# A change to a kernel

A Trainium2 kernel in raw Bass. Each change is traced through the code before it is run; then its result is given, and at the end why.

## The inputs

From the reference program:

~~~python
kernel_name = 'mk_decoder_postln_d1_seqx_r8_51ae5a'
~~~

The reference program's inputs, by name, type and shape:

~~~text
x: float32 [16, 128, 256]
ctx_512: float32 [16, 128, 64]
L0_attn_W_to_kv: float32 [64, 256]
L0_attn_W_compress: float32 [32, 64]
L0_attn_ln_gamma: float32 [32]
L0_attn_ln_beta: float32 [32]
L0_attn_W_q_comp: float32 [32, 32]
L0_attn_W_kv_comp: float32 [64, 32]
L0_attn_W_comp2lat: float32 [64, 32]
L0_attn_W_out_res: float32 [256, 64]
L0_attn_b_out_res: float32 [256]
L0_xattn_Wq: float32 [256, 256]
L0_xattn_Wkv_expand: float32 [512, 64]
L0_xattn_Wout: float32 [256, 256]
L0_ffn_rw1: float32 [256, 128]
L0_ffn_rw2: float32 [128, 8]
L0_ffn_w1: float32 [8, 256, 1024]
L0_ffn_b1: float32 [8, 1024]
L0_ffn_w2: float32 [8, 1024, 256]
L0_ffn_b2: float32 [8, 256]
~~~

## The kernel

This version passes the check below. Parts that the changes do not touch are left out, as marked.

~~~python
from contextlib import ExitStack
import numpy as np
import concourse.bass as bass
from concourse import mybir
from concourse.alu_op_type import AluOpType as ALU
ACT = mybir.ActivationFunctionType
AX = mybir.AxisListType
F32 = mybir.dt.float32
BF16 = mybir.dt.bfloat16
F16 = mybir.dt.float16
I32 = mybir.dt.int32
P = 128
B = 16
D = 256
DC = D // P
LAT = 64
CMP = 32
NS = P // CMP
NG = B // NS
H = 16
HD = D // H
HC = H // NS
E = 8
I = 1024
IC = I // P
TOP = 2
EPS = 1e-5
NEG = -1e30
SW = 2 * P
ST = SW // P
SLOT_BLOCKS = B * P * TOP // SW + E
SLOTS = SLOT_BLOCKS * SW
WARM = (0, 0, 0, 0, 0, 8, 8, 0)
def rope_tables():
    inv = (np.float32(1.0) / np.float32(10000.0) ** (np.arange(0, CMP, 2, dtype=np.float32) / np.float32(CMP))).astype(np.float32)
    fr = np.arange(P, dtype=np.float32)[:, None] * inv[None, :]
    cos = np.concatenate([np.cos(fr), np.cos(fr)], 1).T
    sin = np.concatenate([-np.sin(fr), np.sin(fr)], 1).T
    return np.tile(cos, (NS, 1)).astype(np.float32), np.tile(sin, (NS, 1)).astype(np.float32)
def build(nc, a, out, debug=False):
    with ExitStack() as ctx:
        def sb(name, shape, dt=F32):
            return ctx.enter_context(nc.sbuf_tensor(name, shape, dt))
        def sem(name):
            return ctx.enter_context(nc.semaphore(name))
        bank = [ctx.enter_context(nc.psum_tensor(f"bank{i}", [P, 512], F32)) for i in range(8)]
# ... lines 47 to 50 left out
        X = sb("X", [P, B, D])
        XT = sb("XT", [P, DC, B * P])
        spare = [w1x[:, (E - 2) * 2 * DC * I:].bitcast(F32), w2x[:, (E - 2) * 2 * IC * D:].bitcast(F32)]
        taken = [0, 0]
        def early(side, shape):
            rows, n = shape[0], int(np.prod(shape[1:]))
            v = spare[side][0:rows, taken[side]:taken[side] + n]
            taken[side] += n
            return v.rearrange("p (a b) -> p a b", a=shape[1]) if len(shape) == 3 else v
# ... lines 60 to 74 left out
        ident = sb("ident", [P, P])
# ... lines 76 to 87 left out
        wk = sb("work", [P, 11 * 512])
        def work(n, w=512):
            return wk[:, n * 512:n * 512 + w]
# ... lines 91 to 104 left out
        rmax = [sb(f"rmax{i}", [P, NS]) for i in range(2)]
        rsum = sb("rsum", [P, NS])
        rinv = sb("rinv", [P, H])
        res = sb("res", [P, D])
        SB = SLOT_BLOCKS
        xhl = wk[:, 0:B * D].bitcast(BF16).rearrange("p (b h d) -> p b h d", b=B, h=2)
        hr = [wk[:, B * D:B * D + 512], wk[:, B * D + 512:B * D + 1024]]
        rw1 = sb("rw1", [P, DC, P])
        rw2 = sb("rw2", [P, E])
        b1s = sb("b1s", [P, E * IC])
        zrow = zrow32.bitcast(BF16)
        identh = sb("identh", [P, P], F16)
        trib = sb("trib", [P, P], BF16)
# ... lines 118 to 134 left out
        RING = 4
# ... lines 136 to 141 left out
        CA = XT[:, 0, 0:4 * P].rearrange("p (b k) -> p b k", b=B)
# ... lines 143 to 150 left out
        mv = sb("mv", [P, B, 2])
        rst = sb("rst", [P, B])
# ... lines 153 to 156 left out
        const = sem("const")
# ... lines 158 to 168 left out
        xs = nc.dram_tensor("x_by_slot", (SLOTS, 2 * D), BF16).ap()
        ys = nc.dram_tensor("y_by_slot", (SLOTS, D), F32).ap()
        loads_prep = [(wtokv, a["w_to_kv"]), (wcmpT, a["w_compressT"]), (wresT, a["w_resT"]), (wc2l4, a["w_c2l4"]),
                      (gamma4, a["gamma4"]), (beta4, a["beta4"]), (wbd, a["wbd"]), (cosT, a["cos"]), (sinT, a["sin"])]
        loads_att = [(wq_raw, a["wqx"].rearrange("(c p) n -> p c n", p=P)), (wk_raw, a["wkx"]), (wv_raw, a["wvx"]),
                     (wox, a["wox"].rearrange("(c p) n -> p c n", p=P))]
        HB = B // 2
        (r_x2T, r_x2Tev, r_hT, r_gelu, r_lg, r_r, r_exp, r_tot, r_cr, r_meta, r_hi, r_split, r_zero, r_scat,
         r_ca, r_caT, r_caTev, r_ld, r_b2) = [sem("r_" + n) for n in (
            "x2T", "x2Tev", "hT", "gelu", "lg", "r", "exp", "tot", "cr", "meta", "hi", "split", "zero", "scat",
            "ca", "caT", "caTev", "ld", "b2")]
        (f_turn, f_tev, f_g1, f_gelu, f_hi, f_lo, f_g2, f_yev, f_z) = [sem("f_" + n) for n in (
            "turn", "tev", "g1", "gelu", "hi", "lo", "g2", "yev", "z")]
        f_ld = [sem("f_ld0"), sem("f_ld1")]
        f_st = [sem("f_st0"), sem("f_st1")]
        n_g = [sem(f"n_gather{i}") for i in range(RING)]
# ... lines 185 to 190 left out
        def item(half, p, u):
            if p == 0:
                base = half * (2 * DC * I) + u * I
                return stage[u], w1x[:, bass.ds(base, I)], w1x[:, bass.ds(base + DC * I, I)].bitcast(F16)
            w = w2x[:, bass.ds(half * (IC * 2 * D) + u * IC * D, IC * D)].rearrange("p (c h n) -> p c h n", c=IC // 2, h=2)
            return stage[u].rearrange("p (c n) -> p c n", c=IC // 2), w[:, :, 0, :], w[:, :, 1, :].bitcast(F16)
        @block.sync
        def _(sp):
            for t, src in loads_prep[:8]:
                sp.dma_start(t[:], src).then_inc(ld_prep, 16)
            for c in range(DC):
                sp.dma_start(XT[:, c, :], a["xT"][c * P:(c + 1) * P, :]).then_inc(ld_xT, 16)
            sp.dma_start(sinT[:], a["sin"]).then_inc(ld_prep, 16)
            sp.dma_start(X[:], a["x"].rearrange("(b p) d -> p b d", p=P)).then_inc(ld_x, 16)
# ... lines 205 to 207 left out
            for t, src in ((rw1, a["rw1"].rearrange("(c p) n -> p c n", p=P)), (rw2, a["rw2"]), (b1s, a["b1"]),
                           (zsel, a["zsel"])):
                sp.dma_start(t[:], src).then_inc(r_ld, 16)
            sp.wait_ge(r_zero, 1)
            sp.dma_start(xs.rearrange("(n p) w -> p n w", p=P), zrow.unsqueeze(1).broadcast_to([P, SB * ST, 2 * D])).then_inc(r_zero, 16)
            def load_context(b):
                sp.dma_start(ctxb[:], a["ctxT"][:, bass.ts(b, P)]).then_inc(ld_ctx, 16)
            def load(b, half, p, old):
                if old != "last":
# ... lines 217 to 236 left out
            def fload(n, half, p, old):
                if old:
                    sp.wait_ge(f_turn, n - 1)
                sp.dma_start(e_xb[p].rearrange("p (r w) -> p r w", r=ST),
                             xs[bass.ts(n, SW), :].rearrange("(r p) w -> p r w", p=P)).then_inc(f_ld[p], 16)
            def fstore(n, half, p):
                sp.wait_ge(f_yev, n + 1)
                sp.dma_start(ys[bass.ts(n, SW), :].rearrange("(r p) d -> p r d", p=P),
                             e_y[p].rearrange("p (r d) -> p r d", r=ST)).then_inc(f_st[p], 16)
# ... lines 246 to 299 left out
            def finish(b):
                pool.wait_ge(x_ve, b + 1)
                pool.tensor_tensor(out=rst[:, 0:1], in0=ve[:, 0:1], in1=neg_half[:, 0:1], op=ALU.pow).then_inc(x_rs, 1)
            def context(b):
                pool.wait_ge(x_chi, b + 1)
                pool.tensor_tensor(out=ctx_lo[:], in0=ctxb[:], in1=ctx_hi[:], op=ALU.subtract).then_inc(x_clo, 1)
            def rest(b, half, p, u):
                raw, hi, lo = item(half, p, u)
                pool.wait_ge(x_hi, 2 * b + u + 1)
                pool.tensor_tensor(out=lo, in0=raw, in1=hi, op=ALU.subtract).then_inc(x_conv, 1)
            def batch(b, p, half, where):
                if where != B - 1:
                    context(b + 1)
                rest(b, half, p, 0)
                if where not in (0, 1):
                    finish(b - 2)
                rest(b, half, p, 1)
# ... lines 317 to 339 left out
            def gather(b):
                if b >= RING:
                    pool.wait_ge(n_c2, b - RING + 1)
                for k in range(TOP):
                    pool.indirect_dma_start(yb[k][b % RING], None, ys,
                                            bass.IndirectOffsetOnAxis(ap=slotI[:, k * B + b:k * B + b + 1], axis=0)).then_inc(n_g[b % RING], 16)
# ... lines 346 to 354 left out
        def _(pe):
# ... lines 356 to 383 left out
            def scores(j):
                if j >= 2:
                    pe.wait_ge(a_sub, j - 1)
                bk = bank[j % 2]
                mm(bk[:].rearrange("p (g s) -> p g s", g=NG), identb[:], maskb[:].unsqueeze(1).broadcast_to([P, NG, P]),
                   start=True, stop=False, skip_group_check=True)
                sl = slice(CMP * j, CMP * (j + 1))
                for g in range(NG):
                    last = mm(bk[:, g * P:(g + 1) * P], qr_t[sl, g * P:(g + 1) * P], kr_t[sl, g * P:(g + 1) * P],
                              start=False, stop=(g == NG - 1), skip_group_check=True)
                last.then_inc(a_s, 1)
            def turn(j):
                pe.wait_ge(a_pn, j + 1)
                if j >= 2:
                    pe.wait_ge(a_tev, j - 1)
                for g in range(NG):
                    last = nc.tensor.transpose(bank[2 + j % 2][:, g * P:(g + 1) * P], pr[j % 2][:, g * P:(g + 1) * P], ident[:])
                last.then_inc(a_t, 1)
            def mix(j):
                pe.wait_ge(a_tev, j + 1)
                for g in range(NG):
                    b = NS * g + j
                    last = mm(bank[4][CMP * j:CMP * (j + 1), g * P:(g + 1) * P], vsb[:, b * CMP:(b + 1) * CMP],
                              pT[j % 2][:, g * P:(g + 1) * P], start=True, stop=True)
                last.then_inc(a_o, 1)
# ... lines 409 to 448 left out
            def q_proj(b, part, first):
                if first:
                    pe.wait_ge(l_tev, NS * 2)
                    pe.wait_ge(x_ws, 6)
                elif part == 0:
                    pe.wait_ge(x_klo, b)
                for n in range(part * HC // 2, (part + 1) * HC // 2):
                    dst = bank[4][:, n * P:(n + 1) * P]
                    for c in range(DC):
                        hi = x1T_hi[:, c, bass.ds(b, 1), :].rearrange("p a t -> p (a t)")
                        lo = x1T_lo[:, c, bass.ds(b, 1), :].rearrange("p a t -> p (a t)")
                        w_hi, w_lo = wq_hi[:, c, n * P:(n + 1) * P], wq_lo[:, c, n * P:(n + 1) * P]
                        mm(dst, w_hi, hi, start=(c == 0), stop=False)
                        mm(dst, w_hi, lo, start=False, stop=False)
                        last = mm(dst, w_lo, hi, start=False, stop=(c == DC - 1))
                if part == 1:
                    last.then_inc(x_q, 1)
            def k_proj(b):
                pe.wait_ge(x_clo, b + 1)
                pe.wait_ge(x_qlo, b + 1)
                c_hi, c_lo = ctx_hi[:], ctx_lo[:]
                for n in range(HC):
                    dst = bank[4][:, n * P:(n + 1) * P]
                    w_hi, w_lo = wk_hi[:, n * P:(n + 1) * P], wk_lo[:, n * P:(n + 1) * P]
                    mm(dst, w_hi, c_hi, start=True, stop=False)
                    mm(dst, w_hi, c_lo, start=False, stop=False)
                    last = mm(dst, w_lo, c_hi, start=False, stop=True)
                last.then_inc(x_k, 1)
            def v_proj(b, first):
                if not first:
                    pe.wait_ge(x_vev, b)
                c_hi, c_lo = ctx_hi[:], ctx_lo[:]
                dst = bank[5][:, 0:D]
                mm(dst, c_hi, wv_hi[:], start=True, stop=False)
                mm(dst, c_hi, wv_lo[:], start=False, stop=False)
                mm(dst, c_lo, wv_hi[:], start=False, stop=True).then_inc(x_v, 1)
            def s2(b, j, p, early):
                n = 4 * b + j
                if j == 0:
                    pe.wait_ge(x_klo, b + 1)
                if not early:
                    pe.wait_ge(x_sub, n - 1)
                bk = bank[j % 2]
                mm(bk[:].rearrange("p (g s) -> p g s", g=HC), identb[:], maskb[:].unsqueeze(1).broadcast_to([P, HC, P]),
                   start=True, stop=False, skip_group_check=True)
                sl = slice(CMP * j, CMP * (j + 1))
                for c in range(HC):
                    dst, cs = bk[:, c * P:(c + 1) * P], slice(c * P, (c + 1) * P)
                    mm(dst, q_hi[p][sl, cs], k_hi[p][sl, cs], start=False, stop=False, skip_group_check=True)
                    mm(dst, q_hi[p][sl, cs], k_lo[p][sl, cs], start=False, stop=False, skip_group_check=True)
                    last = mm(dst, q_lo[p][sl, cs], k_hi[p][sl, cs], start=False, stop=(c == HC - 1), skip_group_check=True)
                last.then_inc(x_s, 1)
            def t2(b, j, early):
                n = 4 * b + j
                pe.wait_ge(x_exp, n + 1)
                if not early:
                    pe.wait_ge(x_tev, n - 1)
                for c in range(HC):
                    last = nc.tensor.transpose(bank[2 + j % 2][:, c * P:(c + 1) * P], pr[j % 2][:, c * P:(c + 1) * P], ident[:])
                last.then_inc(x_t, 1)
            def pv2(b, j, p, first):
                n = 4 * b + j
                pe.wait_ge(x_tev, n + 1)
                if j == 0:
                    pe.wait_ge(x_vev, b + 1)
                    if not first:
                        pe.wait_ge(x_on, b)
                for c in range(HC):
                    h = NS * c + j
                    dst = bank[7][:, h * (HD + 1):(h + 1) * (HD + 1)]
                    hi, lo = pT_hi[j % 2][:, c * P:(c + 1) * P], pT_lo[j % 2][:, c * P:(c + 1) * P]
                    mm(dst, hi, v_hi[p][:, h, :], start=True, stop=False)
                    mm(dst, hi, v_lo[p][:, h, :], start=False, stop=False)
                    last = mm(dst, lo, v_hi[p][:, h, :], start=False, stop=True)
                last.then_inc(x_pv, 1)
            def oT_(b, first):
                pe.wait_ge(x_on, b + 1)
                if not first:
                    pe.wait_ge(x_r, b)
                for c in range(DC):
                    last = nc.tensor.transpose(bank[6][:, c * P:(c + 1) * P], on[:, c * P:(c + 1) * P], ident[:])
                last.then_inc(x_oT, 1)
            def wo_(b, first):
                pe.wait_ge(x_oTev, b + 1)
                for c in range(DC):
                    last = mm(bank[6][:, D:2 * D], oT2[:, c * P:(c + 1) * P], wox[:, c, :], start=(c == 0), stop=(c == DC - 1))
                last.then_inc(x_wo, 1)
            def batch(b, p, where):
                first, second, last = where == 0, where == 1, where == B - 1
                s2(b, 0, p, first)
                if not first:
                    t2(b - 1, 3, False)
                    pv2(b - 1, 2, 1 - p, False)
                if not last:
                    q_proj(b + 1, 0, False)
                s2(b, 1, p, first)
                t2(b, 0, first)
                if not first:
                    pv2(b - 1, 3, 1 - p, False)
                if not last:
                    q_proj(b + 1, 1, False)
                s2(b, 2, p, False)
                t2(b, 1, first)
                if not first:
                    oT_(b - 1, second)
                pv2(b, 0, p, first)
                if not last:
                    k_proj(b + 1)
                s2(b, 3, p, False)
                t2(b, 2, False)
                pv2(b, 1, p, first)
                if not last:
                    v_proj(b + 1, False)
                if not first:
                    wo_(b - 1, second)
            q_proj(0, 0, True)
            q_proj(0, 1, True)
            k_proj(0)
            v_proj(0, True)
            batch(0, 0, 0)
            batch(1, 1, 1)
            with pe.Fori(1, HB - 1) as i:
                batch(2 * i, 0, 2)
                batch(2 * i + 1, 1, 2)
            batch(B - 2, 0, 2)
            batch(B - 1, 1, B - 1)
            t2(B - 1, 3, False)
            pv2(B - 1, 2, 1, False)
            pv2(B - 1, 3, 1, False)
            oT_(B - 1, False)
            wo_(B - 1, False)
            for g in range(NG):
                for h in range(2):
                    n = 2 * g + h
                    pe.wait_ge(x_x2, 2 * n + 2)
                    if n >= 2:
                        pe.wait_ge(r_x2Tev, n - 1)
                    for u in range(2):
                        b = 2 * n + u
                        for c in range(DC):
                            last = nc.tensor.transpose(bank[n % 2][:, (u * DC + c) * P:(u * DC + c + 1) * P],
                                                       X[:, b, c * P:(c + 1) * P], ident[:])
                    last.then_inc(r_x2T, 1)
                if g == 0:
                    pe.wait_ge(r_ld, 64)
                pe.wait_ge(r_x2Tev, 2 * g + 2)
                if g >= 2:
                    pe.wait_ge(r_gelu, g - 1)
                for c in range(DC):
                    last = mm(bank[2 + g % 2][:], rw1[:, c, :], XT[:, c, g * 512:(g + 1) * 512], start=(c == 0), stop=(c == DC - 1))
                last.then_inc(r_hT, 1)
                pe.wait_ge(r_gelu, g + 1)
                for u in range(NG):
                    b = NG * g + u
                    last = mm(bank[4][:, b * E:(b + 1) * E], hr[g % 2][:, u * P:(u + 1) * P], rw2[:], start=True, stop=True)
            last.then_inc(r_lg, 1)
            pe.wait_ge(r_tot, 1)
            pe.wait_ge(r_cr, 5)
            mm(bank[5][:, 0:3 * P], onesb[:], Mb, start=True, stop=True).then_inc(r_tot, 1)
            mm(bank[6][:, 0:P], trib[:], Mb[:, 2 * P:3 * P], start=True, stop=True).then_inc(r_tot, 1)
            pe.wait_ge(r_ca, 1)
            for q in range(4):
                last = nc.tensor.transpose(bank[7][:, q * P:(q + 1) * P], CA[:, 4 * q:4 * q + 4, :].rearrange("p b k -> p (b k)"), ident[:])
            last.then_inc(r_caT, 1)
            def turn(n, half, p, early):
                pe.wait_ge(f_ld[p], 16 * (half + 1))
                if not early:
                    pe.wait_ge(f_tev, n)
                for part in range(2):
                    dt, one = ((BF16, identb), (F16, identh))[part]
                    for c in range(DC):
                        for r in range(ST):
                            last = nc.tensor.transpose(
                                bank[6][:].bitcast(dt)[:, ((part * DC + c) * ST + r) * P:((part * DC + c) * ST + r + 1) * P],
                                e_xb[p].bitcast(dt)[:, (r * 2 + part) * D + c * P:(r * 2 + part) * D + (c + 1) * P], one[:])
                last.then_inc(f_turn, 1)
# ... lines 625 to 654 left out
            def expert(n):
                return pe.value_load(bexp[0:1, bass.ds(n, 1)], min_val=0, max_val=E - 1)
            pe.wait_ge(r_meta, 1)
            pe.wait_ge(r_caTev, 1)
            pe.wait_ge(x_conv, 2 * B)
            r_up, r_down = pe.alloc_register("expert_up"), pe.alloc_register("expert_down")
            def two(n, half, first):
                e_n = pe.snap(r_up, min_val=0, max_val=E - 1)
                e_before = pe.snap(r_down, min_val=0, max_val=E - 1)
                up(n, e_n, 1, False)
                turn(n + 1, half, 0, False)
                down(n - 1, e_before, 0, first)
                e_next = expert(n + 1)
                up(n + 1, e_next, 0, False)
                turn(n + 2, half, 1, False)
                down(n, e_n, 1, first)
                pe.reg_load(r_up, bexp[0:1, bass.ds(n + 2, 1)])
                pe.reg_mov(r_down, e_next)
# ... lines 673 to 692 left out
        def _(act):
            A = nc.scalar.activation
            act.wait_ge(p1, 4)
            A(csq, bank[3][:], ACT.Square).then_inc(s1, 1)
            act.wait_ge(p1, 5)
            A(chatT, bank[4][:], ACT.Copy).then_inc(s1, 1)
            act.wait_ge(p1, 10)
            A(vsb.rearrange("p (b d) -> p b d", d=CMP), bank[7][:].rearrange("p (b d) -> p b d", d=CMP), ACT.Copy).then_inc(s1, 1)
            def exps(j):
                act.wait_ge(a_sub, j + 1)
                if j >= 2:
                    act.wait_ge(a_t, j - 1)
                A(pr[j % 2], sc[j % 2], ACT.Exp, scale=float(CMP) ** -0.5).then_inc(a_exp, 1)
            def tev(j):
                act.wait_ge(a_t, j + 1)
                if j >= 2:
                    act.wait_ge(a_o, j - 1)
                A(pT[j % 2], bank[2 + j % 2][:], ACT.Copy).then_inc(a_tev, 1)
            exps(0)
            exps(1)
# ... lines 713 to 727 left out
            def e2(b, j, early):
                n = 4 * b + j
                act.wait_ge(x_sub, n + 1)
                if not early:
                    act.wait_ge(x_t, n - 1)
                A(pr[j % 2], sc[j % 2], ACT.Exp, scale=float(HD) ** -0.5).then_inc(x_exp, 1)
            def tev2(b, j, early):
                n = 4 * b + j
                act.wait_ge(x_t, n + 1)
                if not early:
                    act.wait_ge(x_pv, n - 1)
                A(pT_hi[j % 2], bank[2 + j % 2][:], ACT.Copy).then_inc(x_thi, 1)
            def q_part(b, p):
                act.wait_ge(x_q, b + 1)
                A(q_hi[p], bank[4][:], ACT.Copy).then_inc(x_qhi, 1)
            def k_part(b, p):
                act.wait_ge(x_k, b + 1)
                A(k_hi[p], bank[4][:], ACT.Copy).then_inc(x_khi, 1)
            def v_part(b, p):
                act.wait_ge(x_v, b + 1)
                A(v_hi[p][:, :, 0:HD], bank[5][:, 0:D].rearrange("p (h d) -> p h d", h=H), ACT.Copy).then_inc(x_vhi, 1)
            def context(b, old):
                act.wait_ge(ld_ctx, 16 * (b + 1))
                if old:
                    act.wait_ge(x_v, b)
                A(ctx_hi[:], ctxb[:], ACT.Copy).then_inc(x_chi, 1)
            def part(b, half, p, u):
                raw, hi, _lo = item(half, p, u)
                act.wait_ge(ld_st[u], 16 * (b + 1))
                A(hi, raw, ACT.Copy).then_inc(x_hi, 1)
            def batch(b, half, p, where):
                first, last = where == 0, where == B - 1
                if not first:
                    tev2(b - 1, 3, False)
                e2(b, 0, first)
                if not last:
                    context(b + 1, True)
                part(b, half, p, 0)
                tev2(b, 0, first)
                e2(b, 1, first)
                if not last:
                    q_part(b + 1, 1 - p)
                tev2(b, 1, first)
                e2(b, 2, False)
                if not last:
                    k_part(b + 1, 1 - p)
                tev2(b, 2, False)
                e2(b, 3, False)
                if not last:
                    v_part(b + 1, 1 - p)
                part(b, half, p, 1)
            act.wait_ge(const, 7)
            context(0, False)
            q_part(0, 0)
            k_part(0, 0)
            v_part(0, 0)
            batch(0, 0, 0, 0)
            batch(1, 0, 1, 1)
            with act.Fori(1, HB - 1) as i:
                batch(2 * i, i, 0, 2)
                batch(2 * i + 1, i, 1, 2)
            batch(B - 2, HB - 1, 0, 2)
            batch(B - 1, HB - 1, 1, B - 1)
            tev2(B - 1, 3, False)
            for g in range(NG):
                for h in range(2):
                    n = 2 * g + h
                    act.wait_ge(r_x2T, n + 1)
                    for u in range(2):
                        b = 2 * n + u
                        last = A(XT[:, :, b * P:(b + 1) * P],
                                 bank[n % 2][:, u * D:(u + 1) * D].rearrange("p (c t) -> p c t", c=DC), ACT.Copy)
                    last.then_inc(r_x2Tev, 1)
                act.wait_ge(r_hT, g + 1)
                A(hr[g % 2], bank[2 + g % 2][:], ACT.Gelu).then_inc(r_gelu, 1)
            for g in range(NG):
                A(xhl[:, NG * g:NG * (g + 1), 0, :], X[:, NG * g:NG * (g + 1), :], ACT.Copy).then_inc(r_hi, 1)
            act.wait_ge(r_r, 2)
            A(t_probs, t_probs, ACT.Exp).then_inc(r_exp, 1)
            act.wait_ge(r_caT, 1)
            A(caT, bank[7][:], ACT.Copy).then_inc(r_caTev, 1)
            def fgelu(n, early):
                e = act.value_load(bexp[0:1, bass.ds(n, 1)], min_val=0, max_val=E - 1)
                for m in range(IC):
                    if m % 2 == 0:
                        act.wait_ge(f_g1, 4 * n + 1 + m // 2)
                    if m % (IC // 2) == 0 and not early:
                        act.wait_ge(f_lo, 2 * n - 1 + m // (IC // 2))
                    last = A(e_h[:, m * SW:(m + 1) * SW], bank[m // 2][:, (m % 2) * SW:(m % 2 + 1) * SW], ACT.Gelu,
                             bias=b1s[:, bass.ds(e * IC + m, 1)])
                    if m % 2 == 1:
                        last.then_inc(f_gelu, 1)
            act.wait_ge(r_meta, 1)
            fgelu(0, True)
            with act.Fori(1, SB) as n:
                fgelu(n, False)
        @block.vector
        def _(dve):
            V = nc.vector
# ... lines 827 to 831 left out
            dve.wait_ge(v1, 2)
            V.tensor_scalar(wcm[:], wcm[:], 1.0 / CMP, None, ALU.mult).then_inc(v1, 1)
            dve.wait_ge(v1, 3)
            V.tensor_tensor(out=wcc[:], in0=wcp, in1=wcm[:].unsqueeze(2).broadcast_to([P, DC, CMP]), op=ALU.subtract).then_inc(v1, 1)
            V.tensor_scalar(wbds[:], wbd[:], gamma4[:, 0:1], None, ALU.mult).then_inc(v1, 1)
            dve.wait_ge(p1, 3)
            V.tensor_copy(G4, bank[1][:, 0:D]).then_inc(v1, 1)
# ... lines 839 to 841 left out
            dve.wait_ge(v1, 8)
            V.tensor_scalar(var[:], ss[:], 1.0 / CMP, EPS, ALU.mult, ALU.add).then_inc(v1, 1)
            dve.wait_ge(g1, 2)
            V.tensor_tensor(out=chat.rearrange("p (b k) -> p b k", b=B), in0=bank[3][:].rearrange("p (b k) -> p b k", b=B),
                            in1=rstd[:].unsqueeze(2).broadcast_to([P, B, CMP]), op=ALU.mult).then_inc(v1, 1)
            def rot(bk, bkr, n, dst, tick):
                g3 = lambda t: t.rearrange("p (g s) -> p g s", g=NG)
                dve.wait_ge(p1, tick)
                V.scalar_tensor_tensor(out=g3(rope_a), in0=g3(bank[bkr][:]), scalar=bqkv[:, n + 1:n + 2],
                                       in1=sinT[:].unsqueeze(1).broadcast_to([P, NG, P]), op0=ALU.add, op1=ALU.mult).then_inc(v1, 1)
                V.scalar_tensor_tensor(out=g3(dst), in0=g3(bank[bk][:]), scalar=bqkv[:, n:n + 1],
                                       in1=cosT[:].unsqueeze(1).broadcast_to([P, NG, P]), op0=ALU.add, op1=ALU.mult).then_inc(v1, 1)
            rot(0, 1, 0, qr_t, 7)
            dve.wait_ge(v1, 12)
# ... lines 856 to 862 left out
            def soft(j):
                dve.wait_ge(a_s, j + 1)
                V.tensor_reduce(rmax[j % 2][:], four(bank[j % 2][:]), AX.X, ALU.max).then_inc(a_mx, 1)
                dve.wait_ge(a_mx, j + 1)
                if j >= 2:
                    dve.wait_ge(a_exp, j - 1)
                V.tensor_tensor(out=four(sc[j % 2]), in0=four(bank[j % 2][:]), in1=rmax[j % 2][:].unsqueeze(2).broadcast_to([P, 4, P]),
                                op=ALU.subtract).then_inc(a_sub, 1)
            def norm(j):
                dve.wait_ge(a_exp, j + 1)
                V.tensor_reduce(rsum[:], four(pr[j % 2]), AX.X, ALU.add).then_inc(a_sum, 1)
                dve.wait_ge(a_sum, j + 1)
                V.reciprocal(rinv[:, 0:4], rsum[:]).then_inc(a_inv, 1)
                dve.wait_ge(a_inv, j + 1)
                V.tensor_tensor(out=four(pr[j % 2]), in0=four(pr[j % 2]), in1=rinv[:, 0:4].unsqueeze(2).broadcast_to([P, 4, P]),
                                op=ALU.mult).then_inc(a_pn, 1)
# ... lines 879 to 886 left out
            def x1T_rest(j):
                for n in (2 * j, 2 * j + 1):
                    dve.wait_ge(l_thi, n + 1)
                    for u in range(2):
                        b = NS * (2 * (n % 2) + u) + j
                        last = V.tensor_tensor(out=x1T_lo[:, :, b, :], in0=bank[5 + n % 3][:, u * D:(u + 1) * D].rearrange("p (c t) -> p c t", c=DC),
                                               in1=x1T_hi[:, :, b, :], op=ALU.subtract)
                    last.then_inc(l_tev, 1)
            dve.wait_ge(g1, 1)
            for j in range(NS):
# ... lines 897 to 905 left out
                for g in range(NG):
                    dve.wait_ge(l_st, NG * j + g + 1)
                    V.bn_aggr(mv[:, NG * j + g, :], st6[:, NG * j + g, :]).then_inc(l_ag, 1)
                dve.wait_ge(l_ag, NG * (j + 1))
                sl = slice(NG * j, NG * (j + 1))
                V.tensor_scalar(ve[:, sl], mv[:, sl, 1], EPS, None, ALU.add).then_inc(l_ve, 1)
                dve.wait_ge(l_rs, j + 1)
                for g in range(NG):
                    k, b = NG * j + g, NS * g + j
                    V.tensor_scalar(X[:, b, :], X[:, b, :], mv[:, k, 0:1], rst[:, k:k + 1], ALU.subtract, ALU.mult).then_inc(l_x1, 1)
                if j > 0:
                    x1T_rest(j - 1)
            x1T_rest(NS - 1)
            def soft2(b, j, early):
                n = 4 * b + j
                dve.wait_ge(x_s, n + 1)
                V.tensor_reduce(rmax[j % 2][:], four(bank[j % 2][:]), AX.X, ALU.max).then_inc(x_mx, 1)
                dve.wait_ge(x_mx, n + 1)
                if not early:
                    dve.wait_ge(x_exp, n - 1)
                V.tensor_tensor(out=four(sc[j % 2]), in0=four(bank[j % 2][:]), in1=rmax[j % 2][:].unsqueeze(2).broadcast_to([P, 4, P]),
                                op=ALU.subtract).then_inc(x_sub, 1)
            def q_rest(b, p):
                dve.wait_ge(x_qhi, b + 1)
                V.tensor_tensor(out=q_lo[p], in0=bank[4][:], in1=q_hi[p], op=ALU.subtract).then_inc(x_qlo, 1)
            def k_rest(b, p):
                dve.wait_ge(x_khi, b + 1)
                V.tensor_tensor(out=k_lo[p], in0=bank[4][:], in1=k_hi[p], op=ALU.subtract).then_inc(x_klo, 1)
            def v_rest(b, p):
                dve.wait_ge(x_vhi, b + 1)
                V.tensor_tensor(out=v_lo[p][:, :, 0:HD], in0=bank[5][:, 0:D].rearrange("p (h d) -> p h d", h=H),
                                in1=v_hi[p][:, :, 0:HD], op=ALU.subtract).then_inc(x_vev, 1)
            def p_rest(b, j):
                dve.wait_ge(x_thi, 4 * b + j + 1)
                V.tensor_tensor(out=pT_lo[j % 2], in0=bank[2 + j % 2][:], in1=pT_hi[j % 2], op=ALU.subtract).then_inc(x_tev, 1)
            def norm2(b, first):
                dve.wait_ge(x_pv, 4 * (b + 1))
                o = bank[7][:, 0:H * (HD + 1)].rearrange("p (h d) -> p h d", h=H)
                V.reciprocal(rinv[:], o[:, :, HD]).then_inc(x_rv, 1)
                dve.wait_ge(x_rv, b + 1)
                if not first:
                    dve.wait_ge(x_oT, b)
                V.tensor_tensor(out=on[:, 0:D].rearrange("p (h d) -> p h d", h=H), in0=o[:, :, 0:HD],
                                in1=rinv[:].unsqueeze(2).broadcast_to([P, H, HD]), op=ALU.mult).then_inc(x_on, 1)
            def oTev(b):
                dve.wait_ge(x_oT, b + 1)
                V.tensor_copy(oT2, bank[6][:, 0:D]).then_inc(x_oTev, 1)
            def stats2(b):
                x = X[:, bass.ds(b, 1), :].rearrange("p a d -> p (a d)")
                dve.wait_ge(x_wo, b + 1)
                V.tensor_tensor(out=res[:], in0=bank[6][:, D:2 * D], in1=x, op=ALU.add).then_inc(x_r, 1)
                dve.wait_ge(x_r, b + 1)
                V.bn_stats(st6[:, 0, :], res[:]).then_inc(x_st, 1)
                dve.wait_ge(const, 7)
                dve.wait_ge(x_st, b + 1)
                V.bn_aggr(mv[:, 0, :], st6[:, 0, :]).then_inc(x_ag, 1)
                dve.wait_ge(x_ag, b + 1)
                V.tensor_scalar(ve[:, 0:1], mv[:, 0, 1:2], EPS, None, ALU.add).then_inc(x_ve, 1)
            def x2_(b):
                x = X[:, bass.ds(b, 1), :].rearrange("p a d -> p (a d)")
                dve.wait_ge(x_rs, b + 1)
                V.tensor_scalar(x, res[:], mv[:, 0, 0:1], rst[:, 0:1], ALU.subtract, ALU.mult).then_inc(x_x2, 1)
            def batch(b, p, where):
                first, second, last = where == 0, where == 1, where == B - 1
                soft2(b, 0, first)
                if not first:
                    p_rest(b - 1, 3)
                if not (first or second):
                    stats2(b - 2)
                soft2(b, 1, first)
                p_rest(b, 0)
                if not first:
                    norm2(b - 1, second)
                if not last:
                    q_rest(b + 1, 1 - p)
                soft2(b, 2, False)
                p_rest(b, 1)
                if not first:
                    oTev(b - 1)
                if not (first or second):
                    x2_(b - 2)
                if not last:
                    k_rest(b + 1, 1 - p)
                soft2(b, 3, False)
                p_rest(b, 2)
                if not last:
                    v_rest(b + 1, 1 - p)
            q_rest(0, 0)
            k_rest(0, 0)
            v_rest(0, 0)
            batch(0, 0, 0)
            batch(1, 1, 1)
            with dve.Fori(1, HB - 1) as i:
                batch(2 * i, 0, 2)
                batch(2 * i + 1, 1, 2)
            batch(B - 2, 0, 2)
            batch(B - 1, 1, B - 1)
            p_rest(B - 1, 3)
            stats2(B - 2)
            x2_(B - 2)
            norm2(B - 1, False)
            oTev(B - 1)
# ... lines 1008 to 1010 left out
            def ch(ins):
                step[0] += 1
                ins.then_inc(r_r, 1)
                dve.wait_ge(r_r, step[0])
            e3 = lambda t: t.rearrange("p (b e) -> p b e", b=B)
            be = lambda t: t.unsqueeze(2).broadcast_to([P, B, E])
            eb = lambda t: t.unsqueeze(1).broadcast_to([P, B, E])
            dve.wait_ge(r_lg, 1)
            ch(V.tensor_reduce(t_mx, e3(bank[4][:, 0:P]), AX.X, ALU.max))
            ch(V.tensor_tensor(out=e3(t_probs), in0=e3(bank[4][:, 0:P]), in1=be(t_mx), op=ALU.subtract))
            for g in range(NG):
                dve.wait_ge(r_hi, g + 1)
                V.tensor_tensor(out=xhl[:, NG * g:NG * (g + 1), 1, :].bitcast(F16), in0=X[:, NG * g:NG * (g + 1), :],
                                in1=xhl[:, NG * g:NG * (g + 1), 0, :], op=ALU.subtract).then_inc(r_split, 1)
            dve.wait_ge(r_exp, 1)
            ch(V.tensor_reduce(t_mx, e3(t_probs), AX.X, ALU.add))
            ch(V.reciprocal(t_inv, t_mx))
            ch(V.tensor_tensor(out=e3(t_probs), in0=e3(t_probs), in1=be(t_inv), op=ALU.mult))
            def top(w, M, n):
                ch(V.tensor_reduce(w, e3(t_probs), AX.X, ALU.max))
                ch(V.tensor_tensor(out=e3(t_tmp), in0=e3(t_probs), in1=be(w), op=ALU.is_equal))
                dve.wait_ge(r_cr, 5)
                ch(V.tensor_tensor(out=e3(t_score), in0=e3(t_tmp), in1=eb(rank8[:]), op=ALU.mult))
                ch(V.tensor_reduce(t_pk, e3(t_score), AX.X, ALU.max))
                ch(V.tensor_tensor(out=e3(M), in0=e3(t_score), in1=be(t_pk), op=ALU.is_equal))
                ch(V.tensor_copy(Mb[:, n * P:(n + 1) * P], M))
            top(t_w1, t_M1, 0)
            ch(V.scalar_tensor_tensor(out=t_probs, in0=t_M1, scalar=-2.0, in1=t_probs, op0=ALU.mult, op1=ALU.add))
            top(t_w2, t_M2, 1)
            V.tensor_tensor(out=Mb[:, 2 * P:3 * P], in0=t_M1, in1=t_M2, op=ALU.add).then_inc(r_tot, 1)
            dve.wait_ge(r_tot, 3)
            tot = bank[5]
            te = lambda t: t.rearrange("p (b e) -> p e b", b=B)
# ... lines 1044 to 1088 left out
            def xTev(n, p):
                dve.wait_ge(f_turn, n + 1)
                V.tensor_copy(e_xT[p].bitcast(U16), bank[6][:].bitcast(U16)).then_inc(f_tev, 1)
            def split(n, p, early):
                half = IC * SW // 2
                for h in range(2):
                    dve.wait_ge(f_gelu, 4 * n + 2 * h + 2)
                    if not early:
                        dve.wait_ge(f_g2, n - 1)
                    sl = slice(h * half, (h + 1) * half)
                    V.tensor_copy(e_hi[p][:, sl], e_h[:, sl]).then_inc(f_hi, 1)
                    dve.wait_ge(f_hi, 2 * n + h + 1)
                    V.tensor_tensor(out=e_lo[p][:, sl], in0=e_h[:, sl], in1=e_hi[p][:, sl], op=ALU.subtract).then_inc(f_lo, 1)
            def yev(n, half, p, early):
                dve.wait_ge(f_g2, n + 1)
                if not early:
                    dve.wait_ge(f_st[p], 16 * half)
                V.tensor_copy(e_y[p], bank[4 + p][:]).then_inc(f_yev, 1)
            def fstep(n, half, p):
                xTev(n + 1, 1 - p)
                split(n, p, False)
                yev(n - 1, half, 1 - p, False)
# ... lines 1111 to 1151 left out
def kernel(**inputs):
# ... lines 1153 to 1155 left out
    def arr(name):
        return np.asarray(inputs[name])
# ... lines 1158 to 1165 left out
    def strips(w):
        y = np.zeros((w.shape[0], H, CMP), np.float32)
        y[:, :, :HD] = w.reshape(w.shape[0], H, HD)
        return y.reshape(w.shape[0], H * CMP)
    wxkv = arr("L0_xattn_Wkv_expand")
    cos, sin = rope_tables()
    host = {
        "x": x, "xT": x.T, "ctxT": arr("ctx_512").reshape(B * P, LAT).T,
        "w_to_kv": arr("L0_attn_W_to_kv"), "w_compressT": arr("L0_attn_W_compress").T,
        "w_resT": arr("L0_attn_W_out_res").T, "w_c2l4": np.tile(arr("L0_attn_W_comp2lat"), (1, NS)),
        "gamma4": np.tile(arr("L0_attn_ln_gamma"), NS)[:, None], "beta4": np.tile(arr("L0_attn_ln_beta"), NS)[:, None],
# ... lines 1177 to 1189 left out
    for name, v in host.items():
        v = np.ascontiguousarray(v)
        arrays[f"in_{name}"] = v
        args[name] = nc.dram_tensor(f"in_{name}", v.shape, _mybir.dt.from_np(v.dtype), kind="ExternalInput").ap()
    out = nc.dram_tensor("out_x", (B * P, D), F32, kind="ExternalOutput").ap()
# ... lines 1195 to 1198 left out
~~~

## The check

Each version is built for the chip and then run in the instruction-level simulator with its race detector on. The run must end, and the outputs must be finite and agree with the reference within bounds. A version can fail by a data race, a semaphore race, a deadlock, NaN or inf, wrong values, a read of memory that it has not written, or a refusal by the build. The simulator fills memory that was never written with NaN and refuses most reads of bytes that still belong to an earlier tile.

## Change 1, to the kernel above

~~~diff
--- before.py
+++ after.py
@@ -108,7 +108,6 @@
         res = sb("res", [P, D])
         SB = SLOT_BLOCKS
         xhl = wk[:, 0:B * D].bitcast(BF16).rearrange("p (b h d) -> p b h d", b=B, h=2)
-        hr = [wk[:, B * D:B * D + 512], wk[:, B * D + 512:B * D + 1024]]
         rw1 = sb("rw1", [P, DC, P])
         rw2 = sb("rw2", [P, E])
         b1s = sb("b1s", [P, E * IC])
@@ -173,9 +172,9 @@
         loads_att = [(wq_raw, a["wqx"].rearrange("(c p) n -> p c n", p=P)), (wk_raw, a["wkx"]), (wv_raw, a["wvx"]),
                      (wox, a["wox"].rearrange("(c p) n -> p c n", p=P))]
         HB = B // 2
-        (r_x2T, r_x2Tev, r_hT, r_gelu, r_lg, r_r, r_exp, r_tot, r_cr, r_meta, r_hi, r_split, r_zero, r_scat,
+        (r_x, r_x2T, r_x2Tev, r_hev, r_hT, r_gelu, r_lg, r_r, r_exp, r_tot, r_cr, r_meta, r_hi, r_split, r_zero, r_scat,
          r_ca, r_caT, r_caTev, r_ld, r_b2) = [sem("r_" + n) for n in (
-            "x2T", "x2Tev", "hT", "gelu", "lg", "r", "exp", "tot", "cr", "meta", "hi", "split", "zero", "scat",
+            "x", "x2T", "x2Tev", "hev", "hT", "gelu", "lg", "r", "exp", "tot", "cr", "meta", "hi", "split", "zero", "scat",
             "ca", "caT", "caTev", "ld", "b2")]
         (f_turn, f_tev, f_g1, f_gelu, f_hi, f_lo, f_g2, f_yev, f_z) = [sem("f_" + n) for n in (
             "turn", "tev", "g1", "gelu", "hi", "lo", "g2", "yev", "z")]
@@ -474,9 +473,11 @@
                     mm(dst, w_hi, c_lo, start=False, stop=False)
                     last = mm(dst, w_lo, c_hi, start=False, stop=True)
                 last.then_inc(x_k, 1)
-            def v_proj(b, first):
+            def v_proj(b, first, routed):
                 if not first:
                     pe.wait_ge(x_vev, b)
+                if routed:
+                    pe.wait_ge(r_hev, b - 3)
                 c_hi, c_lo = ctx_hi[:], ctx_lo[:]
                 dst = bank[5][:, 0:D]
                 mm(dst, c_hi, wv_hi[:], start=True, stop=False)
@@ -521,15 +522,29 @@
                     mm(dst, hi, v_lo[p][:, h, :], start=False, stop=False)
                     last = mm(dst, lo, v_hi[p][:, h, :], start=False, stop=True)
                 last.then_inc(x_pv, 1)
-            def oT_(b, first):
+            def oT_(b, first, routed):
                 pe.wait_ge(x_on, b + 1)
                 if not first:
                     pe.wait_ge(x_r, b)
+                if routed:
+                    pe.wait_ge(r_x2Tev, b - 1)
                 for c in range(DC):
                     last = nc.tensor.transpose(bank[6][:, c * P:(c + 1) * P], on[:, c * P:(c + 1) * P], ident[:])
                 last.then_inc(x_oT, 1)
-            def wo_(b, first):
+            def x2_turn(b):
+                pe.wait_ge(x_x2, b + 1)
+                for c in range(DC):
+                    last = nc.tensor.transpose(bank[6][:, c * P:(c + 1) * P], res[:, c * P:(c + 1) * P], ident[:])
+                return last
+            def hidden(b):
+                pe.wait_ge(r_x2Tev, b + 1)
+                for c in range(DC):
+                    last = mm(bank[5][:, D:D + P], rw1[:, c, :], XT[:, c, bass.ts(b, P)], start=(c == 0), stop=(c == DC - 1))
+                last.then_inc(r_hT, 1)
+            def wo_(b, first, turned):
                 pe.wait_ge(x_oTev, b + 1)
+                if turned:
+                    x2_turn(b - 1)
                 for c in range(DC):
                     last = mm(bank[6][:, D:2 * D], oT2[:, c * P:(c + 1) * P], wox[:, c, :], start=(c == 0), stop=(c == DC - 1))
                 last.then_inc(x_wo, 1)
@@ -547,10 +562,13 @@
                     pv2(b - 1, 3, 1 - p, False)
                 if not last:
                     q_proj(b + 1, 1, False)
+                if where >= 3:
+                    pe.wait_ge(x_vev, b + 1)
+                    hidden(b - 3)
                 s2(b, 2, p, False)
                 t2(b, 1, first)
                 if not first:
-                    oT_(b - 1, second)
+                    oT_(b - 1, second, where >= 3)
                 pv2(b, 0, p, first)
                 if not last:
                     k_proj(b + 1)
@@ -558,50 +576,43 @@
                 t2(b, 2, False)
                 pv2(b, 1, p, first)
                 if not last:
-                    v_proj(b + 1, False)
+                    v_proj(b + 1, False, where >= 3)
                 if not first:
-                    wo_(b - 1, second)
+                    wo_(b - 1, second, where >= 2)
             q_proj(0, 0, True)
             q_proj(0, 1, True)
             k_proj(0)
-            v_proj(0, True)
+            v_proj(0, True, False)
+            pe.wait_ge(r_ld, 64)
             batch(0, 0, 0)
             batch(1, 1, 1)
-            with pe.Fori(1, HB - 1) as i:
-                batch(2 * i, 0, 2)
-                batch(2 * i + 1, 1, 2)
-            batch(B - 2, 0, 2)
+            batch(2, 0, 2)
+            batch(3, 1, 3)
+            with pe.Fori(2, HB - 1) as i:
+                batch(2 * i, 0, 3)
+                batch(2 * i + 1, 1, 3)
+            batch(B - 2, 0, 3)
             batch(B - 1, 1, B - 1)
             t2(B - 1, 3, False)
             pv2(B - 1, 2, 1, False)
             pv2(B - 1, 3, 1, False)
-            oT_(B - 1, False)
-            wo_(B - 1, False)
-            for g in range(NG):
-                for h in range(2):
-                    n = 2 * g + h
-                    pe.wait_ge(x_x2, 2 * n + 2)
-                    if n >= 2:
-                        pe.wait_ge(r_x2Tev, n - 1)
-                    for u in range(2):
-                        b = 2 * n + u
-                        for c in range(DC):
-                            last = nc.tensor.transpose(bank[n % 2][:, (u * DC + c) * P:(u * DC + c + 1) * P],
-                                                       X[:, b, c * P:(c + 1) * P], ident[:])
-                    last.then_inc(r_x2T, 1)
-                if g == 0:
-                    pe.wait_ge(r_ld, 64)
-                pe.wait_ge(r_x2Tev, 2 * g + 2)
-                if g >= 2:
-                    pe.wait_ge(r_gelu, g - 1)
-                for c in range(DC):
-                    last = mm(bank[2 + g % 2][:], rw1[:, c, :], XT[:, c, g * 512:(g + 1) * 512], start=(c == 0), stop=(c == DC - 1))
-                last.then_inc(r_hT, 1)
+            hidden(B - 3)
+            oT_(B - 1, False, True)
+            wo_(B - 1, False, True)
+            pe.wait_ge(r_hev, B - 2)
+            hidden(B - 2)
+            def logits(g):
                 pe.wait_ge(r_gelu, g + 1)
-                for u in range(NG):
-                    b = NG * g + u
-                    last = mm(bank[4][:, b * E:(b + 1) * E], hr[g % 2][:, u * P:(u + 1) * P], rw2[:], start=True, stop=True)
-            last.then_inc(r_lg, 1)
+                for b in range(NG * g, NG * (g + 1)):
+                    last = mm(bank[4][:, b * E:(b + 1) * E], XT[:, 0, b * P:(b + 1) * P], rw2[:], start=True, stop=True)
+                return last
+            for g in range(NG - 1):
+                logits(g)
+            pe.wait_ge(x_r, B)
+            x2_turn(B - 1).then_inc(r_x2T, 1)
+            pe.wait_ge(r_hev, B - 1)
+            hidden(B - 1)
+            logits(NG - 1).then_inc(r_lg, 1)
             pe.wait_ge(r_tot, 1)
             pe.wait_ge(r_cr, 5)
             mm(bank[5][:, 0:3 * P], onesb[:], Mb, start=True, stop=True).then_inc(r_tot, 1)
@@ -751,6 +762,18 @@
                 if old:
                     act.wait_ge(x_v, b)
                 A(ctx_hi[:], ctxb[:], ACT.Copy).then_inc(x_chi, 1)
+            def keep_x2(b):
+                act.wait_ge(x_x2, b + 1)
+                A(X[:, bass.ds(b, 1), :].rearrange("p a d -> p (a d)"), res[:], ACT.Copy).then_inc(r_x, 1)
+            def x2T_out(b, tail):
+                if tail:
+                    act.wait_ge(r_x2T, 1)
+                else:
+                    act.wait_ge(x_wo, b + 2)
+                A(XT[:, :, bass.ts(b, P)], bank[6][:, 0:D].rearrange("p (c t) -> p c t", c=DC), ACT.Copy).then_inc(r_x2Tev, 1)
+            def hidden_out(b):
+                act.wait_ge(r_hT, b + 1)
+                A(XT[:, 0, bass.ts(b, P)], bank[5][:, D:D + P], ACT.Copy).then_inc(r_hev, 1)
             def part(b, half, p, u):
                 raw, hi, _lo = item(half, p, u)
                 act.wait_ge(ld_st[u], 16 * (b + 1))
@@ -771,11 +794,17 @@
                 e2(b, 2, False)
                 if not last:
                     k_part(b + 1, 1 - p)
+                if where >= 3:
+                    hidden_out(b - 3)
                 tev2(b, 2, False)
                 e2(b, 3, False)
                 if not last:
                     v_part(b + 1, 1 - p)
+                if where >= 2:
+                    keep_x2(b - 2)
                 part(b, half, p, 1)
+                if where >= 2:
+                    x2T_out(b - 2, False)
             act.wait_ge(const, 7)
             context(0, False)
             q_part(0, 0)
@@ -783,25 +812,34 @@
             v_part(0, 0)
             batch(0, 0, 0, 0)
             batch(1, 0, 1, 1)
-            with act.Fori(1, HB - 1) as i:
-                batch(2 * i, i, 0, 2)
-                batch(2 * i + 1, i, 1, 2)
-            batch(B - 2, HB - 1, 0, 2)
+            batch(2, 1, 0, 2)
+            batch(3, 1, 1, 3)
+            with act.Fori(2, HB - 1) as i:
+                batch(2 * i, i, 0, 3)
+                batch(2 * i + 1, i, 1, 3)
+            batch(B - 2, HB - 1, 0, 3)
             batch(B - 1, HB - 1, 1, B - 1)
             tev2(B - 1, 3, False)
-            for g in range(NG):
-                for h in range(2):
-                    n = 2 * g + h
-                    act.wait_ge(r_x2T, n + 1)
-                    for u in range(2):
-                        b = 2 * n + u
-                        last = A(XT[:, :, b * P:(b + 1) * P],
-                                 bank[n % 2][:, u * D:(u + 1) * D].rearrange("p (c t) -> p c t", c=DC), ACT.Copy)
-                    last.then_inc(r_x2Tev, 1)
-                act.wait_ge(r_hT, g + 1)
-                A(hr[g % 2], bank[2 + g % 2][:], ACT.Gelu).then_inc(r_gelu, 1)
-            for g in range(NG):
+            hidden_out(B - 3)
+            def gelu(g):
+                act.wait_ge(r_hev, NG * (g + 1))
+                A(XT[:, 0, g * 512:(g + 1) * 512], XT[:, 0, g * 512:(g + 1) * 512], ACT.Gelu).then_inc(r_gelu, 1)
+            def x2_part(g):
+                act.wait_ge(r_x, NG * (g + 1))
                 A(xhl[:, NG * g:NG * (g + 1), 0, :], X[:, NG * g:NG * (g + 1), :], ACT.Copy).then_inc(r_hi, 1)
+            keep_x2(B - 2)
+            for g in range(NG - 1):
+                gelu(g)
+            x2T_out(B - 2, False)
+            hidden_out(B - 2)
+            x2_part(0)
+            x2_part(1)
+            keep_x2(B - 1)
+            x2T_out(B - 1, True)
+            hidden_out(B - 1)
+            gelu(NG - 1)
+            x2_part(2)
+            x2_part(3)
             act.wait_ge(r_r, 2)
             A(t_probs, t_probs, ACT.Exp).then_inc(r_exp, 1)
             act.wait_ge(r_caT, 1)
@@ -950,8 +988,10 @@
             def oTev(b):
                 dve.wait_ge(x_oT, b + 1)
                 V.tensor_copy(oT2, bank[6][:, 0:D]).then_inc(x_oTev, 1)
-            def stats2(b):
+            def stats2(b, kept=True):
                 x = X[:, bass.ds(b, 1), :].rearrange("p a d -> p (a d)")
+                if kept:
+                    dve.wait_ge(r_x, b)
                 dve.wait_ge(x_wo, b + 1)
                 V.tensor_tensor(out=res[:], in0=bank[6][:, D:2 * D], in1=x, op=ALU.add).then_inc(x_r, 1)
                 dve.wait_ge(x_r, b + 1)
@@ -962,16 +1002,15 @@
                 dve.wait_ge(x_ag, b + 1)
                 V.tensor_scalar(ve[:, 0:1], mv[:, 0, 1:2], EPS, None, ALU.add).then_inc(x_ve, 1)
             def x2_(b):
-                x = X[:, bass.ds(b, 1), :].rearrange("p a d -> p (a d)")
                 dve.wait_ge(x_rs, b + 1)
-                V.tensor_scalar(x, res[:], mv[:, 0, 0:1], rst[:, 0:1], ALU.subtract, ALU.mult).then_inc(x_x2, 1)
+                V.tensor_scalar(res[:], res[:], mv[:, 0, 0:1], rst[:, 0:1], ALU.subtract, ALU.mult).then_inc(x_x2, 1)
             def batch(b, p, where):
                 first, second, last = where == 0, where == 1, where == B - 1
                 soft2(b, 0, first)
                 if not first:
                     p_rest(b - 1, 3)
-                if not (first or second):
-                    stats2(b - 2)
+                if where >= 2:
+                    stats2(b - 2, where >= 3)
                 soft2(b, 1, first)
                 p_rest(b, 0)
                 if not first:
@@ -995,10 +1034,12 @@
             v_rest(0, 0)
             batch(0, 0, 0)
             batch(1, 1, 1)
-            with dve.Fori(1, HB - 1) as i:
-                batch(2 * i, 0, 2)
-                batch(2 * i + 1, 1, 2)
-            batch(B - 2, 0, 2)
+            batch(2, 0, 2)
+            batch(3, 1, 3)
+            with dve.Fori(2, HB - 1) as i:
+                batch(2 * i, 0, 3)
+                batch(2 * i + 1, 1, 3)
+            batch(B - 2, 0, 3)
             batch(B - 1, 1, B - 1)
             p_rest(B - 1, 3)
             stats2(B - 2)
~~~

### Trace

1. Hunks in order.
 - `hr` is removed; semaphores `r_x` and `r_hev` are added.
 - PE: `v_proj` gains `routed` (waits `r_hev >= b-3`). `oT_` gains `routed` (waits `r_x2Tev >= b-1`).
 - PE: new `x2_turn` transposes `res` into bank 6 columns 0:256. New `hidden` multiplies XT by rw1 into bank 5 columns 256:384. `wo_` may run `x2_turn(b-1)` first.
 - PE batch and loops: batches 2 and 3 are peeled, Fori starts at 2, and the tail is rewritten with `logits` from XT[:, 0].
 - ACT: new `keep_x2` (res to X), `x2T_out` (bank 6 to XT), `hidden_out` (bank 5 to XT[:, 0]); the tail has an in-place Gelu on XT and reordered `x2_part`.
 - DVE: `stats2` waits `r_x >= b`; `x2_` writes `res` in place; loops peeled.

2. Batch indices. In DVE batch b, `stats2(b-2)` precedes `x2_(b-2)`. In PE batch b, `wo_(b-1)` runs `x2_turn(b-2)`, which waits `x_x2 >= b-1`. In ACT batch b, `keep_x2(b-2)` waits the same count. `where` is 15 for the last batch, so `where >= 3` holds there.

3. PE batch 2: `wo_(1, False, True)` waits `x_oTev >= 2`, then `x2_turn(0)` waits `x_x2 >= 1`. DVE batch 2 performs `oTev(1)` and then `x2_(0)`, before `k_rest(3)`. `x2_(0)` needs `x_rs >= 1`, from pool `finish(0)` in pool batch 2. Does the pool get there? Its order is `context(3)`, `rest`, `finish(0)`. `context(3)` needs `x_chi`, from ACT batch 2 early; `rest(u=0)` needs `x_hi`, also ACT batch 2 early. It closes. Bank 6 columns 0:256 are then overwritten after `oTev(1)` read them, which the `x_oTev >= 2` wait orders.

4. Bank 6 readers: `wo_(1)` writes columns 256:512 while DVE could still be reading bank 6. `stats2(0)` read them before `x_r = 1`, and `oT_(1)` waited `x_r >= 1`. ACT `x2T_out(0)` waits `x_wo >= 2`, so both the transposes and wo are complete. The next bank-6 PE write is `oT_(2, routed)` in batch 3, which waits `r_x2Tev >= 1`: x2T_out(0). Good.
 DVE `stats2(1)` in batch 3 also waits `x_wo >= 2`, and reads bank 6 columns 256:512 while ACT `x2T_out(0)` reads columns 0:256 of bank 6. Is that a PSUM bank conflict? `stats2` also waits `r_x >= b`, that is `r_x >= 1`, from `keep_x2(0)`. ACT order in batch 2 is `keep_x2(0)`, `part`, `x2T_out(0)`, so `r_x >= 1` does not imply that `x2T_out(0)` has finished. No line in `stats2` waits for `r_x2Tev`.

5. Does any other chain order x2T_out(0) against stats2(1)? DVE batch 3 runs `soft2(3,0)`, `p_rest(2,3)`, `stats2(1)`. `p_rest(2,3)` waits `x_thi >= 4*2+3+1 = 12`, incremented by ACT `tev2(2,3)`. That is the first item of ACT batch 3, after `x2T_out(0)` in ACT program order. The PSUM page states that ScalarE's queue is strict FIFO; tev2's completion therefore follows x2T_out's PSUM read. So they are ordered: `x2T_out` precedes `p_rest(2,3)`, which precedes `stats2(1)`. The conflict closes for every loop batch, as `p_rest(b-1,3)` always precedes `stats2(b-2)`.
 Tail: DVE runs `p_rest(15,3)`, then `stats2(14)`. ACT runs `x2T_out(13)` in batch 15, then `tev2(15,3)`: ordered. ACT `x2T_out(14, False)` in the tail waits `x_wo >= 16`. DVE `stats2(15)`, in the left-out lines just after `oTev`, waits `x_wo >= 16` and `r_x >= 15`. In ACT, `keep_x2(14)` comes first, then three gelus, then `x2T_out(14)`.

6. So in the tail, `stats2(15)` reads bank 6 columns 256:512 on DVE once `x_wo = 16` and `r_x = 15`, while ACT `x2T_out(14)` reads columns 0:256 once `x_wo = 16`. No `tev2` separates them here. Is there an order? DVE lines 1008 onward are left out, but `stats2(B-1)` must be there, since `r_x` and `x_r >= B` are needed, and its body is printed. Nothing in it waits for `r_x2Tev >= 15`. ACT `x2T_out(14)` does not wait on `x_r`. The two are reads of disjoint columns of the same bank and quadrants. The Trainium skill's PSUM page says that even ScalarE-read with VectorE-read collides on hardware.
 Whether the simulator's detector counts two reads is tested by the passing code: `rot` and ACT copies give no sure pair. In the old `v_rest` and `p_rest`, DVE waits for ACT's copy, for data reasons. The timing: gelu(0..2) of 512 columns run after `keep_x2(14)`; `stats2(15)`'s add can start at once. A read-read pair has no data hazard, so a race in the ordinary sense does not arise, but a bank check may flag it.

7. `res` hazards. `stats2(b)` writes `res`; its previous readers are `keep_x2(b-1)` (`r_x >= b`, waited) and PE `x2_turn(b-1)`. The wait `x_wo >= b+1` covers `wo_(b)`, which follows `x2_turn(b-1)` on PE; matmuls complete in order. Good. For the first, `stats2(0, False)` has no prior reader. `x2_(b)` in place waits `x_rs`, which follows `x_ve`, so `bn_stats` is done.
 Tail: `x2_turn(15)` after `wait x_r >= 16`, `x_x2 >= 16`; bank 6 columns 0:256 then need `x2T_out(14)` finished. PE before it ran `hidden(14)`, which waits `r_x2Tev >= 15`. Good. `x_r >= 16` orders the bank read of `stats2(15)`.

8. XT use. `CA` and other XT aliases are used after routing. During attention, XT was read in prep only from the printed lines; whether XT's bytes carry something live is in left-out lines 60 to 150. `CA` is XT[:, 0, 0:512], used after logits. The printed `early` areas lie in w1x/w2x, and `qr_t` and others are unseen; if any attention buffer aliased XT, old code would not show it. This stays open.
 `hidden(b)` reads XT block b, and `hidden_out(b)` overwrites XT[:, 0, b] after `r_hT >= b+1`: the two K-chunk matmuls have finished. Good.

9. Bank 5. PE batch 3: after `q_proj(4,1)`, waits `x_vev >= 4`, then `hidden(0)` writes columns 256:384. `v_rest(3)` runs in DVE batch 2's end: satisfiable. In batch 15 the wait is `x_vev >= 16`; `v_rest(15)` is in DVE batch 14. Good. It overlaps no DVE read of bank 5. `hidden(0)` waits `r_x2Tev >= 1`: ACT batch 2 end. PE batch 3's earlier items do not feed ACT batch 2's end except `x_wo >= 2`, issued in PE batch 2. Closes.
 `hidden_out(0)` in ACT batch 3 after `k_part(4)`; `v_proj(4, routed)` waits `r_hev >= 1`. `hidden_out` for b-3 needs PE `hidden(b-3)`, issued before `k_proj`. Closes. Flags: `start=True` in another column group of bank 5 occurs only after the v group has closed; harmless.
 Tail: `hidden(13)` follows `wo_(14)` on PE, whose `v_rest(15)` wait is already met. `hidden(14)` waits `r_hev >= 14`; `hidden(15)` waits `r_hev >= 15`. Matching counts.

10. Deadlock in the tail. PE: `hidden(13)`, `oT_(15)` waits `r_x2Tev >= 14` (x2T_out(13), ACT batch 15 end, after `x_wo >= 15` from PE batch 15). `wo_(15)` runs `x2_turn(14)`, waits `x_x2 >= 15`: DVE `x2_(14)` in the tail, needing `x_wo >= 15`, `r_x >= 14`: ACT `keep_x2(13)` in batch 15. Fine. ACT: `hidden_out(13)`, `keep_x2(14)`, gelu(0..2) need `r_hev >= 12`; `x2T_out(14)` needs `x_wo >= 16`; `hidden_out(14)` needs PE `hidden(14)`. PE logits(0..2) need `r_gelu >= 3`. ACT `keep_x2(15)` needs `x_x2 >= 16`. ACT `x2T_out(15)` needs `r_x2T >= 1`. All are acyclic.
 Within batches: ACT `keep_x2(b-2)` follows `v_part(b+1)`, which needs PE `v_proj(b+1)`; PE `x2_turn` comes after `v_proj`. DVE `x2_(b-2)` precedes both. Fine.

11. Bank 4 logits in the tail: the last bank-4 reader is `k_rest(15)`; `x_klo` was waited in `s2(15,0)`. Gelu in place on XT waits `r_hev` counts, incremented on the same queue, so same-engine order is covered. `logits(0)` runs after ACT gelu(1), which touches other columns: `hidden(14)` before it on PE waits `r_x2Tev >= 15`, from `x2T_out(14)` behind the gelus. Bank 5 `hidden(15)` against ACT: `hidden_out(14)` has completed.

12. xhl aliases wk[0:4096]. `sc`, `pr`, `pT`, `on`, `oT2` may live in work. `x2_part(0)` now writes xhl batches 0:8 (wk columns 0:2048) before `keep_x2(15)`. It follows `hidden_out(14)`, which waits `r_hT >= 15`; PE `hidden(14)` follows `wo_(15)` and every pv2, so PE and DVE attention reads are over. `res` is separate. X read by `x2_part(0)` waits `r_x >= 4`. For `x2_part(2)` and (3), `r_x >= 16` is reached by `keep_x2(15)`. DVE split reads X after `r_hi`. Good. PE reads of `oT2` in `wo_(15)` precede `hidden(14)`.

13. Old waits lost: the old tail's `x_x2` waits gave PE and ACT knowledge that X was final; now `keep_x2` writes X on ACT. Left-out code after routing that reads X (final residual) on DVE follows `r_hi`-ordered splits. `stats2(b)` reads X block b, while `keep_x2(b)` writes it after `x_x2 >= b+1`. Ordered. Register-valued waits such as `r_x >= b` with b = 2i-2 resemble existing `x_r >= b`. `rw1` gets `r_ld >= 64` before batch 0; zsel, rw1, rw2 and b1s make the four loads, issued by SP before `r_zero`, so available early.

14. Weighing. Every data hazard traced has an ordering line. The riskiest accesses are the two bank-6 reads of the tail in step 6, which no printed line orders; they are disjoint reads that no data error can follow from in the simulator, though a bank check could report them. The unseen aliases of XT are the other risk. The forecast is a pass, with a data race as the alternative.

Verdict before the run: it passes the check (chance of passing: 62 in 100).

### Result

The version failed with a data race.

~~~text
PsumBankConflict: PSUM bank conflict (core 0): Activation READ(bank6) and the earlier DVE READ(bank6) both use PSUM bank 6, partitions 0-31, and nothing orders them: the earlier instruction is DVE instruction #484 and engine Activation is only synchronized with DVE instructions through #483.
Prior Instruction I-6260 : DVE TensorTensor wait:S[x_wo]>=16 out=[dt.float32@res_set:[[256, 128], [1, 256]]] in=[dt.float32@bank6_set+256:[[512, 128], [1, 256]], dt.float32@X_set+3840:[[4096, 128], [1, 256]]] op=AluOpType.add  update:S[x_r]++1
Current Instruction I-5381 : ACT Activation wait:S[x_wo]>=16 out=[dt.float32@XT_set+1792:[[4096, 128], [2048, 2], [1, 128]]] in=[dt.float32@bank6_set:[[512, 128], [1, 256]], 0, 1, 0] func=ActivationFunctionType.Copy  update:S[r_x2Tev]++1
~~~

## Trying a fix

Step 6 found this pair. DVE #484 is the add of `stats2(15)`, raising `x_r`; the Activation read is `x2T_out(14)`. Both wait only `x_wo >= 16`. The repair can order ACT after that add; `x_r >= B` before the tail call does so.

~~~diff
--- before.py
+++ after.py
@@ -831,4 +831,5 @@
             for g in range(NG - 1):
                 gelu(g)
+            act.wait_ge(x_r, B)
             x2T_out(B - 2, False)
             hidden_out(B - 2)
~~~

The sixteenth `x_r` increment comes from the named add, so ACT reads bank 6 only after it. No cycle arises: the add needs `x_wo >= 16` and `r_x >= 15`, and `keep_x2(14)` precedes the new wait. The loop pairs stay ordered through `tev2` and `p_rest`. What remains is an unprinted alias of `XT`, or of `st6` under the earlier `x2_part` writes, which the first stop may have hidden. Chance of passing: 82 in 100.

The patched version passed the check.

The run confirms that the wait on `x_r` closes the reported pair, and it reported no second fault; the patched version was not run on a chip. The call `stats2(B - 1)` is in left-out lines, but the message shows its add, with its read of block 15 of `X` and its `x_r` increment. It is a cure. It gives up starting `x2T_out(14)` before the add; `hidden_out(14)` behind it on ACT waits too. A wait on `r_x2Tev` before the add would also order the pair. "Both wait only `x_wo >= 16`" is false: the add also waits for `r_x >= 15`.

## Why change 1 failed

The rule comes from the message and the PSUM page of the Trainium skill alike: two engines may not be unordered on one bank and quadrant, even read against read. Before the change no printed ACT line read bank 6; ACT took the turned x2 from `bank[n % 2]`.

On a chip the page reports an error and mostly wrong read data when such reads overlap. In the failing version nothing prevents overlap; whether the two fall together was not run.

The trace in hindsight. Step 6 correctly saw that no printed line orders the pair. Step 14 then discounted it as "disjoint reads that no data error can follow from in the simulator". Step 6 likewise held that a race in the ordinary sense does not arise. Both steps allowed that a bank check might report the pair, but weighed that too low. The check's list does not name a bank conflict, yet the result counts it as a data race. Step 6 had itself cited the page that settles the matter for the chip, so the unordered pair should have moved the forecast to a data race before the run.

Step 5 was sound for the loop: `p_rest(b - 1, 3)` waits on a later ACT instruction. The tail lacks that for block 15. Step 12 miscounted: `x2_part(0)` writes xhl batches 0:4 alone, and `x2_part(1)` writes 4:8; that count does not matter to the order. Its claim that every DVE attention read is over by then is too broad. In the failing version `x2T_out(14)` and `hidden_out(14)` do not wait for `stats2(15)`, and even the patch waits only for its add, not for the `bn_stats` and `bn_aggr` behind it. Whether `st6` lies under the `xhl` writes is not printed; the patched run reported no fault there.

Any XT alias of the kind that step 8 left open is in the patched version too, with the same XT writes; that run reported no fault.

To carry over. When a change gives a second engine an access to a PSUM bank, require an order, direct or through other engines' semaphores, for every pair of accesses by the two engines to that bank and quadrant, reads and disjoint columns included, and check the peeled tail apart from the loop.
